# A change to a kernel

A Trainium2 kernel in raw Bass. Each change is traced through the code before it is run; then its result is given, and at the end why.

## The inputs

From the reference program:

~~~python
kernel_name = 'mk_perceiver_d2_seqx_r8_4ee57b'
~~~

The reference program's inputs, by name, type and shape:

~~~text
x: float32 [16, 64, 256]
ctx_512: float32 [16, 128, 64]
L0_xattn_Wq: float32 [2048, 256]
L0_xattn_w_kc_q: float32 [16, 128, 192]
L0_xattn_w_kc_kv: float32 [16, 128, 64]
L0_xattn_W_qr: float32 [16, 192, 64]
L0_xattn_W_kr: float32 [16, 64, 64]
L0_xattn_Wo: float32 [256, 2048]
L0_attn_c_attn_w: float32 [256, 768]
L0_attn_c_attn_b: float32 [768]
L0_attn_c_proj_w: float32 [256, 256]
L0_attn_c_proj_b: float32 [256]
L0_attn_cam_gate: float32 [128]
L0_attn_cam_w0: float32 [1]
L0_attn_cam_w1: float32 [1]
L0_ffn_w_gate: float32 [1024, 256]
L0_ffn_w_up: float32 [1024, 256]
L0_ffn_w_down: float32 [256, 1024]
L0_ffn_ln_weight: float32 [1024]
L1_xattn_Wq: float32 [2048, 256]
L1_xattn_w_kc_q: float32 [16, 128, 192]
L1_xattn_w_kc_kv: float32 [16, 128, 64]
L1_xattn_W_qr: float32 [16, 192, 64]
L1_xattn_W_kr: float32 [16, 64, 64]
L1_xattn_Wo: float32 [256, 2048]
L1_attn_W_Q: float32 [16, 256, 128]
L1_attn_b_Q: float32 [16, 128]
L1_attn_W_K: float32 [16, 256, 128]
L1_attn_b_K: float32 [16, 128]
L1_attn_W_V: float32 [16, 256, 128]
L1_attn_b_V: float32 [16, 128]
L1_attn_W_O: float32 [16, 128, 256]
L1_attn_b_O: float32 [256]
L1_ffn_w_gating: float32 [2, 256, 1024]
L1_ffn_w_linear: float32 [1024, 256]
~~~

## The kernel

This version passes the check below. Parts that the changes do not touch are left out, as marked.

~~~python
from contextlib import ExitStack
import numpy as np
import concourse.bass as bass
from concourse import mybir
ALU = mybir.AluOpType
ACT = mybir.ActivationFunctionType
AX = mybir.AxisListType
F32 = mybir.dt.float32
F16 = mybir.dt.float16
BF16 = mybir.dt.bfloat16
F8 = mybir.dt.float8e4
P = 128
B, S, D = 16, 64, 256
L, DC, DCQ, R, K = 128, 64, 192, 64, 128
H = 16
PAIRS = H // 2
TILES = B * S // P
CC = D // P
TH = TILES // 2
# ... lines 20 to 26 left out
BIG = 3.0e38
# ... lines 28 to 31 left out
def wait(eng, sem, value):
    if isinstance(value, int) and value <= 0:
        return
    eng.wait_ge(sem, value)
def settle(eng, n, passed):
    if not isinstance(n, int):
        eng.sem_inc(passed)
def accumulate(nc, out, factors):
    last = len(factors) - 1
    for n, (lhs, rhs) in enumerate(factors):
        mm = nc.tensor.matmul(out, lhs, rhs, start=(n == 0), stop=(n == last))
    return mm
def split_factors(hi, lo, other_hi, other_lo):
    return [(hi, other_hi), (hi, other_lo), (lo, other_hi)]
# ... lines 46 to 48 left out
    normed, turned = g.sem(f"{tag}_normed"), g.sem(f"{tag}_turned")
# ... lines 50 to 61 left out
        rows = slice(*groups[q])
# ... lines 63 to 66 left out
        rows = slice(*groups[q])
# ... lines 68 to 75 left out
    def transpose(pe, k):
        pe.wait_ge(normed, 2 * k + 2)
        wait(pe, hi_done if store else lo_done, k - 1)
        for j in range(2):
            for c in range(CC):
                mm = nc.tensor.transpose(turn[k % 2][:, c, j, :], m.all_xn[:, 2 * k + j, c * P:(c + 1) * P],
                                         m.ident[:])
        mm.then_inc(turned, 1)
# ... lines 84 to 113 left out
    ln.statistics, ln.scale, ln.lows = statistics, scale, lows
# ... lines 115 to 132 left out
        for out, first, table in ((m.kv2[:, :, 0, :], kv[:], cos),
                                  (crossed[:, :, 0:hd], kv[:, :, hd:DC], sin[:, :, 0:hd]),
                                  (crossed[:, :, hd:DC], kv[:, :, 0:hd], sin[:, :, hd:DC])):
# ... lines 136 to 141 left out
    bank = [g.bank[k][:] for k in (6, 7)]
# ... lines 143 to 175 left out
    HD = P // 2
    def high(act, n, u, half):
        act.wait_ge(done, products * (2 * n + half + 1))
        src = g.bank[first_bank + half][:].rearrange("p (b s) -> p b s", b=BH)
# ... lines 180 to 184 left out
        src = g.bank[first_bank + half][:].rearrange("p (b s) -> p b s", b=BH)
# ... lines 186 to 194 left out
    raw = own.enter_context(nc.sbuf_tensor("raw_attn", [P, CC, 3 * D], F32))
    loaded, stepped = g.sem("attn_loaded"), g.sem("attn_stepped")
    def load(eng):
        eng.dma_start(raw[:], a["l0_attn_w"]).then_inc(loaded, 16)
        for dst, name in ((m.attn_proj, "l0_proj_w"), (m.qk_bias, "l0_qk_bias"), (m.cam_gate, "l0_gate_vec")):
            eng.dma_start(dst[:], a[name]).then_inc(g.l0_loaded, 16)
        for dst, name in ((m.v_bias, "l0_v_bias"), (m.proj_bias, "l0_proj_bias"), (m.cam_w0, "l0_w0"),
                          (m.cam_w1, "l0_w1"), (m.ln_weight, "l0_ln_weight")):
            n = dst.shape[1]
            eng.dma_start(dst[:], a[name].rearrange("(a n) -> a n", a=1).broadcast_to([P, n]))\
                .then_inc(g.l0_loaded, 16)
        eng.dma_start(m.mask[:], a["pair_mask"]).then_inc(g.l0_loaded, 16)
        eng.dma_start(m.ident_h[:], a["ident_h"]).then_inc(g.l0_loaded, 16)
# ... lines 208 to 214 left out
    prep.load, prep.split = load, split
# ... lines 216 to 223 left out
    inverse = own.enter_context(nc.sbuf_tensor("ffn_inverse", [P, 3], F32))
# ... lines 225 to 242 left out
        after(nc.gpsimd.tensor_tensor(out=inverse[:], in0=m.ffn_mean[:], in1=minus_one[:], op=ALU.pow))
# ... lines 244 to 256 left out
        def sb(name, shape, dt):
            return own.enter_context(nc.sbuf_tensor(name, shape, dt))
# ... lines 259 to 265 left out
        loaded = [g.sem(f"p0_loaded{u}") for u in range(2)]
# ... lines 267 to 282 left out
        block = own.enter_context(nc.Block())
# ... lines 284 to 297 left out
            def step(n, u, i, more):
                wait(sp, m_done, n - 1)
                wait(sp, o_done, n - 1)
                for dst, name in ((wqr, "l0_wqr"), (wkr, "l0_wkr"), (wkcq, "l0_wkcq"), (wq, "l0_wq"),
                                  (wkv, "l0_wkv"), (wo, "l0_wo")):
                    sp.dma_start(dst[u][:], a[name][n]).then_inc(loaded[u], 16)
                if isinstance(n, int) and n == 1:
                    keys.sync(sp)
                    prep.load(sp)
# ... lines 307 to 350 left out
            def step(n, u, i, more):
                v = 1 - u
                if more:
                    multiply_a(n + 1, v, i + u)
                project(n, u, 0)
                if more:
                    multiply_b(n + 1, v)
                    multiply_o(n + 1, v)
                    multiply_m(n + 1, v)
                project(n, u, 1)
                if isinstance(n, int) and n in KEY_GROUPS:
                    keys.tensor(pe, KEY_GROUPS[n])
# ... lines 363 to 386 left out
            def step(n, u, i, more):
                v = 1 - u
                if more:
                    keep_a(n + 1)
                lat.high(act, n, u, 0)
                if more:
                    keep_b(n + 1)
                    keep_o(n + 1)
                    keep_m(n + 1, v)
                lat.high(act, n, u, 1)
                if isinstance(n, int) and n in KEY_GROUPS:
                    keys.scalar(act, KEY_GROUPS[n])
# ... lines 399 to 410 left out
            def step(n, u, i, more):
                lat.low(dve, n, u, 0)
                if more:
                    keep_m(n + 1, 1 - u)
                lat.low(dve, n, u, 1)
                if isinstance(n, int) and n in KEY_GROUPS:
                    keys.vector(dve, KEY_GROUPS[n])
# ... lines 418 to 425 left out
        def sb(name, shape, dt):
            return own.enter_context(nc.sbuf_tensor(f"{tag}_{name}", shape, dt))
        probs = [sb(f"probs{u}", [P, PAIRS, L], F32) for u in range(2)]
        probs_t = [sb(f"probs_t{u}", [P, PAIRS, P], F32) for u in range(2)]
        keys = [sb(f"keys{u}", [P, DC], F32) for u in range(2)]
        ctx_t = sb("ctx_t", [P, PAIRS, 2, S], F32)
        neg_max = [sb(f"neg_max{u}", [P, PAIRS], F32) for u in range(2)]
        total = [sb(f"total{u}", [P, PAIRS], F32) for u in range(2)]
        inverse = [sb(f"inverse{u}", [P, PAIRS], F32) for u in range(2)]
        scored, maxed, exped = g.sem(f"{tag}_scored"), g.sem(f"{tag}_maxed"), g.sem(f"{tag}_exped")
        inverted, normed = g.sem(f"{tag}_inverted"), g.sem(f"{tag}_normed")
        turned, turn_kept = g.sem(f"{tag}_turned"), g.sem(f"{tag}_turn_kept")
        keys_kept, mixed, mix_kept = g.sem(f"{tag}_keys"), g.sem(f"{tag}_mixed"), g.sem(f"{tag}_mix_kept")
        out_done, added = g.sem(f"{tag}_out"), g.sem(f"{tag}_added")
        ln = normalise_steps(nc, g, f"{tag}_ln", groups=((0, TH), (TH, TILES - 1), (TILES - 1, TILES)))
        score_bank = [g.bank[k][:].rearrange("p (n l) -> p n l", n=HP) for k in (0, 1)]
        turn_bank = [g.bank[k][:].rearrange("p (n l) -> p n l", n=HP) for k in (2, 3)]
        mix_bank, out_bank = [g.bank[4][:], g.bank[6][:]], g.bank[5][:, 0:D]
        block = own.enter_context(nc.Block())
# ... lines 445 to 448 left out
        def tile_loop(eng, step, after=lambda i: None):
# ... lines 450 to 502 left out
            def step(i, head, middle, tail):
                for u in range(2):
                    j = 2 * i + u
                    if head:
                        for q in range(2):
                            act.wait_ge(maxed, 2 * j + q + 1)
                            wait(act, turned, 2 * j + q - 3)
                            for n in range(q * HP, (q + 1) * HP):
                                e = nc.scalar.activation(probs[u][:, n, :], score_bank[q][:, n - q * HP, :],
                                                         ACT.Exp, bias=neg_max[u][:, n:n + 1],
                                                         accum_out=total[u][:, n:n + 1])
                            e.then_inc(exped, 1)
# ... lines 515 to 518 left out
            def step(i, head, middle, tail):
                for u in range(2):
                    j = 2 * i + u
                    if head:
                        wait(pool, mixed, j - 1)
                        nc.gpsimd.tensor_copy(keys[u][:], m.kv2[:, j, 0, :]).then_inc(keys_kept, 1)
                    if head:
                        for q in range(2):
                            at = slice(q * HP, (q + 1) * HP)
                            pool.wait_ge(inverted, 2 * j + q + 1)
                            nc.gpsimd.tensor_tensor(
                                out=probs[u][:, at, :], in0=probs[u][:, at, :],
                                in1=inverse[u][:, at].unsqueeze(2).broadcast_to([P, HP, L]),
                                op=ALU.mult).then_inc(normed, 1)
# ... lines 533 to 584 left out
def self_attention_cam(nc, g):
    m = g.m
    SCALE = 1.0 / float(np.sqrt(D // H))
    with ExitStack() as own:
        def sb(name, shape, dt=F32):
            return own.enter_context(nc.sbuf_tensor(f"sa_{name}", shape, dt))
        qk = [sb(f"qk{u}", [P, 4, P]) for u in range(2)]
        v = [sb(f"v{u}", [P, D]) for u in range(2)]
        masked = [sb(f"masked{w}", [P, P]) for w in range(2)]
        probs = [sb(f"probs{w}", [P, P]) for w in range(2)]
        probs_t = [sb(f"probs_t{w}", [P, P]) for w in range(2)]
        neg_max = [sb(f"neg_max{w}", [P, 1]) for w in range(2)]
        total = [sb(f"total{w}", [P, 1]) for w in range(2)]
        inverse = [sb(f"inverse{w}", [P, 1]) for w in range(2)]
# ... lines 599 to 601 left out
        qk_done, v_done = g.sem("sa_qk_done"), g.sem("sa_v_done")
        qk_kept, v_kept = g.sem("sa_qk_kept"), g.sem("sa_v_kept")
        scored = [g.sem(f"sa_scored{w}") for w in range(2)]
        maxed = [g.sem(f"sa_maxed{w}") for w in range(2)]
        exped = [g.sem(f"sa_exped{w}") for w in range(2)]
        inverted = [g.sem(f"sa_inverted{w}") for w in range(2)]
        normed = [g.sem(f"sa_normed{w}") for w in range(2)]
        turned = [g.sem(f"sa_turned{w}") for w in range(2)]
        turn_kept = [g.sem(f"sa_turn_kept{w}") for w in range(2)]
        cam_done, cam_tanh, cam_kept = g.sem("sa_cam_done"), g.sem("sa_cam_tanh"), g.sem("sa_cam_kept")
        mixed, mix_kept = g.sem("sa_mixed"), g.sem("sa_mix_kept")
        out_done, added, biased = g.sem("sa_out"), g.sem("sa_added"), g.sem("sa_biased")
        weighed = g.sem("sa_weighed")
        qk_bank = g.bank[0][:].rearrange("p (k n) -> p k n", k=4)
        v_bank, out_bank = g.bank[1][:, 0:D], g.bank[5][:, 0:D]
        score_bank = [g.bank[2][:, w * P:(w + 1) * P] for w in range(2)]
        turn_bank = [g.bank[3][:, 0:P], g.bank[6][:, 0:P]]
        cam_bank = g.bank[4][:, 0:P]
        mix_bank = g.bank[7][:, 0:D].rearrange("p (c n) -> p c n", c=CC)
        prep = ternary_weight_steps(nc, g, own)
        block = own.enter_context(nc.Block())
# ... lines 623 to 701 left out
        def _(act):
# ... lines 703 to 715 left out
            def step(i, u, head, tail, ahead):
# ... lines 717 to 725 left out
                if head:
                    act.wait_ge(cam_done, i + 1)
                    wait(act, scored[1], i - 1)
                    nc.scalar.activation(cam[u][:], cam_bank, ACT.Tanh,
                                         scale=m.cam_gate[:]).then_inc(cam_tanh, 1)
# ... lines 731 to 797 left out
def ternary_ffn(nc, g):
    m = g.m
    FT, TWOS = FFN // P, TILES // 2
    with ExitStack() as own:
        def sb(name, shape, dt=F32):
            return own.enter_context(nc.sbuf_tensor(f"tf_{name}", shape, dt))
# ... lines 804 to 822 left out
        down_done, added = g.sem("tf_down"), g.sem("tf_added")
# ... lines 824 to 828 left out
        block = own.enter_context(nc.Block())
# ... lines 830 to 888 left out
        def _(act):
# ... lines 890 to 892 left out
            def silu(t):
                for q in range(2):
                    act.wait_ge(gated, 2 * t + q + 1)
                    wait(act, multiplied, 2 * (t - 2) + q + 1)
                    nc.scalar.activation(gate[t % 2][:, q, :], gate_bank[q], ACT.Silu,
                                         scale=gate_scale[:, t:t + 1]).then_inc(silued, 1)
# ... lines 899 to 902 left out
            def sum_squares(t):
                act.wait_ge(multiplied, 2 * t + 2)
                wait(act, squared, t)
                nc.scalar.activation(square[:], h[t // 2 % 2][:, t % 2, :], ACT.Square,
                                     accum_out=squares[:, t:t + 1]).then_inc(squared, 1)
# ... lines 908 to 918 left out
        def _(dve):
# ... lines 920 to 981 left out
            def add(t):
# ... lines 983 to 1012 left out
def cross_project_rotary(nc, g):
    m, a = g.m, g.a
    NCH = 2 * DCQ // P
    with ExitStack() as own:
        def sb(name, shape, dt=F32):
            return own.enter_context(nc.sbuf_tensor(f"r1_{name}", shape, dt))
# ... lines 1019 to 1027 left out
        loaded = g.r1_loaded
        tables, cleared = g.sem("r1_tables"), g.sem("r1_cleared")
# ... lines 1030 to 1039 left out
        LOADS, HD = 6, P // 2
        BLOCKS = ((0, 0, P, 0), (1, 0, HD, 0), (1, HD, P, 1), (2, 0, P, 1))
        ln = normalise_steps(nc, g, "ln1")
        block = own.enter_context(nc.Block())
# ... lines 1044 to 1050 left out
            def step(n, u, i, more):
                for k in range(STEPS):
                    pool.wait_ge(turned_high, STEPS * n + k + 1)
                    wait(pool, big_used, STEPS * n + k - 2)
                    nc.gpsimd.tensor_tensor(out=turned_lo[k % NCH][:], in0=turned_q[k % NCH][:],
                                            in1=turned_hi[k % NCH][:], op=ALU.subtract).then_inc(turned_low, 1)
# ... lines 1057 to 1061 left out
            def step(n, u, i, more):
                if isinstance(n, int) and n < 2:
                    return
                sp.wait_ge(g_done, n - 1)
                sp.wait_ge(a_done, n - 1)
                sp.wait_ge(o_done, n - 1)
                load_rotary_pair(nc, g, sp, n, u)
            pair_loop(sp, step)
        @block.tensor
        def _(pe):
# ... lines 1072 to 1080 left out
            def multiply_a(n, u):
                wait(pe, a_kept, n)
                for k in range(2):
                    at = k * DCQ // 2
# ... lines 1085 to 1096 left out
            def big(n, u, k):
                half, c = k // NCH, k % NCH
# ... lines 1099 to 1101 left out
                factors = []
                for q in range(CC):
                    xs = [x[:, q, half * TH:(half + 1) * TH, :] for x in (m.xt_hi, m.xt_lo)]
# ... lines 1105 to 1107 left out
            def fold(n, u, k):
                half, c = k // NCH, k % NCH
# ... lines 1110 to 1112 left out
                factors = []
# ... lines 1114 to 1145 left out
        def _(act):
# ... lines 1147 to 1160 left out
            def keep_o(n):
                act.wait_ge(o_done, n + 1)
                nc.scalar.activation(m.out_mat[:, n, :], o_bank, ACT.Copy).then_inc(o_kept, 1)
            def high(n, k):
                act.wait_ge(rotated, STEPS * n + k + 1)
                wait(act, big_used, STEPS * n + k - 2)
                nc.scalar.activation(turned_hi[k % NCH][:], turned_q[k % NCH][:],
                                     ACT.Copy).then_inc(turned_high, 1)
            def step(n, u, i, more):
                v = 1 - u
                for k in range(STEPS):
                    high(n, k)
                    if k == 1 and not (isinstance(n, int) and n == 0):
                        lat.high(act, n - 1, v, 1)
                    if more and k == 2:
                        keep_g(n + 1, v)
                    if more and k == 3:
                        keep_a(n + 1, v)
                    if k == 4:
                        lat.high(act, n, u, 0)
                        if more:
                            keep_o(n + 1)
# ... lines 1183 to 1189 left out
        def _(dve):
            def keep_g(n, u):
                for c in range(CC):
                    dve.wait_ge(g_hi, CC * n + c + 1)
                    ins = nc.vector.tensor_tensor(big_lo[u][:, c, :], g_bank[c], big_hi[u][:, c, :],
                                                  ALU.subtract)
                ins.then_inc(g_lo, 1)
            def keep_a(n, u):
                dve.wait_ge(a_hi, n + 1)
                for c, lo, hi, h in BLOCKS:
                    cols = slice(h * DC, (h + 1) * DC)
                    ins = nc.vector.tensor_tensor(fold_lo[u][lo:hi, :, c, cols], a_bank[lo:hi, :, c, :],
                                                  fold_hi[u][lo:hi, :, c, cols], ALU.subtract)
                ins.then_inc(a_kept, 1)
            def rotate(n, k):
                dve.wait_ge(big_done, STEPS * n + k + 1)
                wait(dve, turned_low, STEPS * n + k - 2)
                src = big_bank[k % 2][:].rearrange("p (b s) -> p b s", b=BH)
                for w, table in enumerate((qcos, qsin)):
                    ins = nc.vector.tensor_tensor(
                        turned_q[k % NCH][:, w, :].rearrange("p (b s) -> p b s", b=BH), src,
                        table[:, k % NCH, :].unsqueeze(1).broadcast_to([P, BH, S]), ALU.mult)
                ins.then_inc(rotated, 1)
            def step(n, u, i, more):
                v = 1 - u
                for k in range(STEPS):
                    rotate(n, k)
                    if k == 1 and not (isinstance(n, int) and n == 0):
                        lat.low(dve, n - 1, v, 1)
                    if more and k == 2:
                        keep_g(n + 1, v)
                    if more and k == 3:
                        keep_a(n + 1, v)
                lat.low(dve, n, u, 0)
            for q in range(2):
                ln.statistics(dve, q)
            for q in range(2):
                ln.scale(dve, q)
# ... lines 1228 to 1230 left out
            dve.wait_ge(tables, 32)
            pair_loop(dve, step)
            lat.low(dve, PAIRS - 1, 1, 1)
def load_rotary_attention(nc, g, eng):
    m, a = g.m, g.a
    for v in range(2):
        eng.dma_start(m.ra_raw[v][:], a["l1_attn_w"][v]).then_inc(g.ra_loaded[v], 16)
        eng.dma_start(m.ra_bias[v][:], a["l1_attn_b"][v]).then_inc(g.ra_bias_loaded[v], 16)
        eng.dma_start(m.ra_v_bias[v][:], a["l1_attn_bv"][v]).then_inc(g.ra_v_bias_loaded[v], 16)
    for dst, name in ((m.ra_cos, "rcos"), (m.ra_sin, "rsin"), (m.ra_mask, "causal_mask")):
        eng.dma_start(dst[:], a[name]).then_inc(g.ra_tables, 16)
    eng.dma_start(m.ra_out_bias[:], a["l1_attn_bo"].rearrange("(a n) -> a n", a=1).broadcast_to([P, D]))\
        .then_inc(g.ra_tables, 16)
    eng.dma_start(m.ra_wo[:], a["l1_attn_wo"]).then_inc(g.ra_wo_loaded, 16)
def self_attention_rotary(nc, g):
# ... lines 1246 to 1251 stand in the diff
        raw, bias, v_bias, wo = m.ra_raw, m.ra_bias, m.ra_v_bias, m.ra_wo
        cos, sin, mask, out_bias = m.ra_cos, m.ra_sin, m.ra_mask, m.ra_out_bias
        w_hi = [sb(f"w_hi{v}", [P, 3, CC, P], F16) for v in range(2)]
# ... lines 1255 to 1266 stand in the diff
        inverse = [sb(f"inverse{f}", [P, TH]) for f in range(2)]
        loaded, bias_loaded, v_bias_loaded, tables = g.ra_loaded, g.ra_bias_loaded, g.ra_v_bias_loaded, g.ra_tables
        biased, w_split = g.sem("ra_biased"), g.sem("ra_split")
# ... lines 1270 to 1333 stand in the diff
                                        op=ALU.subtract).then_inc(w_split, 1)
            split_low(0, 0)
            pool.wait_ge(tables, 64)
# ... lines 1337 to 1343 stand in the diff
                    for k in range(2):
                        pool.wait_ge(crossing, 2 * n + k + 1)
                        nc.gpsimd.tensor_tensor(out=direct[e][k][:], in0=direct[e][k][:],
                                                in1=crossed[k][:], op=ALU.add).then_inc(roped, 1)
# ... lines 1348 to 1358 stand in the diff
                    nc.gpsimd.tensor_tensor(out=wo_lo[:, heads, :], in0=wo[:, heads, :], in1=wo_hi[:, heads, :],
                                            op=ALU.subtract).then_inc(wo_low, 1)
# ... lines 1361 to 1444 stand in the diff
                    for t in range(TH):
                        ins = nc.scalar.activation(probs[1 - e][:, t, :], masked[1 - e][:, t, :], ACT.Exp,
                                                   bias=neg_max[1 - e][:, t:t + 1], scale=-1.0,
                                                   accum_out=total[1 - e][:, t:t + 1])
                    ins.then_inc(exped, 1)
                if project:
                    act.wait_ge(v_done, n + 1)
                    wait(act, mixed, n - 3)
# ... lines 1453 to 1463 stand in the diff
                    nc.scalar.activation(wo_hi[:, heads, :], wo[:, heads, :], ACT.Copy).then_inc(wo_high, 1)
            split_high(0, 0, 1)
# ... lines 1466 to 1473 stand in the diff
                src = qk_bank[k][:].rearrange("p (b s) -> p b s", b=BH)
                for dst, lo, out_lo, table, rows in (
                        (direct[e][k], 0, 0, cos, P), (crossed[k], HD, 0, sin, HD),
# ... lines 1477 to 1512 stand in the diff
                    dve.wait_ge(exped, n)
                    wait(dve, normed, n - 2)
# ... lines 1515 to 1522 stand in the diff
def gated_ffn_fp8(nc, g):
    m, a = g.m, g.a
    FT = FFN // P
    with ExitStack() as own:
        def sb(name, shape, dt=F32):
            return own.enter_context(nc.sbuf_tensor(f"gf_{name}", shape, dt))
        w8 = [sb("gate_w8", [P, CC, FFN], F8), sb("up_w8", [P, CC, FFN], F8), sb("down_w8", [P, FT, D], F8)]
        x8 = sb("x8", [P, CC, TILES, P], F8)
        gate = [sb(f"gate{q}", [P, 512], BF16) for q in range(2)]
        gate_act = [sb(f"gate_act{u}", [P, 2, 512], BF16) for u in range(2)]
        up = [sb(f"up{u}", [P, 2, 512], BF16) for u in range(2)]
        h = [sb(f"h{u}", [P, 2, 512], BF16) for u in range(2)]
# ... lines 1535 to 1540 left out
        down_done, down_kept, added = g.sem("gf_down"), g.sem("gf_down_kept"), g.sem("gf_added")
        stored = g.sem("gf_stored")
        def store_x8(turn, k):
            return nc.scalar.activation(x8[:, :, 2 * k:2 * k + 2, :], turn, ACT.Copy, saturate=False)
# ... lines 1545 to 1549 left out
        block = own.enter_context(nc.Block())
# ... lines 1551 to 1556 left out
        def _(sp):
            def step(i, u):
                if has(i, 4):
                    sp.wait_ge(added, i - 3)
                    sp.dma_start(a["out"].rearrange("(t p) d -> t p d", p=P)[i - 4], m.x[:, i - 4, :])\
                        .then_inc(stored, 16)
# ... lines 1563 to 1597 left out
        def _(act):
            def step(i, u):
                v = 1 - u
                if has(i, 0):
                    for q in range(2):
                        act.wait_ge(upped, 2 * i + q + 1)
                        wait(act, multiplied, 2 * (i - 2) + q + 1)
                        nc.scalar.activation(up[u][:, q, :], up_bank[q], ACT.Copy).then_inc(up_kept, 1)
                        act.wait_ge(gate_kept, 2 * i + q + 1)
                        nc.scalar.activation(gate_act[u][:, q, :], gate[q][:],
                                             ACT.Gelu_apprx_tanh).then_inc(gelued, 1)
                if has(i, 3):
                    act.wait_ge(down_done, i - 2)
                    wait(act, added, i - 4)
                    nc.scalar.activation(down[v][:], down_bank, ACT.Copy).then_inc(down_kept, 1)
# ... lines 1613 to 1645 left out
def build_program(nc, a):
    with ExitStack() as ctx:
        def sb(name, shape, dt=F32):
            return ctx.enter_context(nc.sbuf_tensor(name, shape, dt))
        bank = [ctx.enter_context(nc.psum_tensor(f"bank{k}", [P, 512], F32)) for k in range(8)]
        m = Fields()
        m.x = sb("x_res", [P, TILES, D])
        m.xt_hi, m.xt_lo = sb("xt_hi", [P, CC, TILES, P], F16), sb("xt_lo", [P, CC, TILES, P], F16)
        m.kcos, m.ksin = sb("kcos_sb", [P, DC]), sb("ksin_sb", [P, DC])
        m.ident, m.ident_h = sb("ident_sb", [P, P]), sb("ident_h_sb", [P, P], BF16)
# ... lines 1656 to 1668 left out
        g.m, g.a, g.bank = m, a, bank
        layer_sems = []
        def sem(name):
            layer_sems.append(nc.alloc_semaphore(name=name))
            return layer_sems[-1]
        g.sem = sem
        g.fixed = g.sem("fixed")
        g.passed = ctx.enter_context(nc.semaphore("passed"))
# ... lines 1677 to 1679 left out
        g.ra_v_bias_loaded = [ctx.enter_context(nc.semaphore(f"ra_v_bias_loaded{v}")) for v in range(2)]
        g.ra_tables, g.ra_wo_loaded = (ctx.enter_context(nc.semaphore(f"ra_{n}")) for n in ("tables", "wo_loaded"))
        g.gf_loaded = ctx.enter_context(nc.semaphore("gf_loaded"))
        with ExitStack() as layer:
            def lb(name, shape, dt=F32):
                return layer.enter_context(nc.sbuf_tensor(f"l0_{name}", shape, dt))
# ... lines 1686 to 1695 left out
            m.q_stack = layer.enter_context(nc.sbuf_tensor("l0_q_stack", [P, B, H, S], F16))
# ... lines 1697 to 1705 left out
        m.ra_bias, m.ra_v_bias = ([sb(f"ra_{n}{v}", [P, w]) for v in range(2)] for n, w in (("bias", 2), ("v_bias", 1)))
        m.ra_cos, m.ra_sin, m.ra_mask = sb("ra_cos", [P, S]), sb("ra_sin", [P, S]), sb("ra_mask", [P, P])
        m.ra_out_bias, m.ra_wo = sb("ra_out_bias", [P, D]), sb("ra_wo", [P, H, D])
        with ExitStack() as layer:
            m.q_stack = layer.enter_context(nc.sbuf_tensor("l1_q_stack", [P, B, H, S], F16))
# ... lines 1711 to 1716 left out
def shape_tables():
    def angles(n, dim):
        inv = (1.0 / np.float32(10000.0) ** (np.arange(0, dim, 2, dtype=np.float32) / np.float32(dim)))
        return np.arange(n, dtype=np.float32)[:, None] * inv.astype(np.float32)[None, :]
    half = DC // 2
    block = np.arange(P) // S
    pair_mask = np.where(block[:, None] == block[None, :], 0.0, -1e30).astype(np.float32)
    kv = np.repeat(angles(L, DC), 2, axis=1)
    ksin = np.sin(kv)
    ksin[:, :half] *= -1.0
    feature = np.arange(2 * DCQ) % DCQ
    q = np.repeat(angles(S, DCQ), 2, axis=1)
    qsin = np.roll(np.sin(q), DCQ // 2, axis=1)
    qsin[:, DCQ // 2:] *= -1.0
    qcos, qsin = (t.astype(np.float32)[:, feature].T.reshape(-1, P, S).transpose(1, 0, 2)
                  for t in (np.cos(q), qsin))
    r = np.concatenate([angles(S, P)] * 2, axis=1).T
# ... lines 1734 to 1741 stand in the diff
            "ident": np.eye(P, dtype=np.float32), "pair_mask": pair_mask,
            "ident_h": np.eye(P, dtype=mybir.dt.np(BF16)), "kcos": np.cos(kv).astype(np.float32),
            "ksin": ksin.astype(np.float32)}
def chunks(w):
    w = np.asarray(w)
    return w.reshape(-1, P, w.shape[1]).transpose(1, 0, 2)
def laid_out(inputs):
    arrays = {}
    def put(name, a):
        arrays[name] = np.ascontiguousarray(a)
    put("x", np.asarray(inputs["x"]).reshape(B * S, D))
    put("ctx", np.asarray(inputs["ctx_512"]))
# ... lines 1754 to 1763 left out
    bias = np.asarray(inputs["L0_attn_c_attn_b"])
    put("l0_qk_bias", bias[:2 * D].reshape(4, P).T)
    put("l0_v_bias", bias[2 * D:])
# ... lines 1767 to 1806 left out
~~~

## The check

Each version is built for the chip and then run in the instruction-level simulator with its race detector on. The run must end, and the outputs must be finite and agree with the reference within bounds. A version can fail by a data race, a semaphore race, a deadlock, NaN or inf, wrong values, a read of memory that it has not written, or a refusal by the build. The simulator fills memory that was never written with NaN and refuses most reads of bytes that still belong to an earlier tile.

## Change 1, to the kernel above

~~~diff
--- before.py
+++ after.py
@@ -1246,6 +1246,7 @@
     m, a = g.m, g.a
     SCALE = 1.0 / float(np.sqrt(P))
     HD = P // 2
+    TP = TH // 2
     with ExitStack() as own:
         def sb(name, shape, dt=F32):
             return own.enter_context(nc.sbuf_tensor(f"ra_{name}", shape, dt))
@@ -1255,12 +1256,12 @@
         w_lo = [sb(f"w_lo{v}", [P, 3, CC, P], F16) for v in range(2)]
         direct = [[sb(f"direct{f}{k}", [P, TH, P]) for k in range(2)] for f in range(2)]
         crossed = [sb(f"crossed{k}", [P, TH, P]) for k in range(2)]
-        v_sb = [sb(f"v{f}", [P, TH, P]) for f in range(4)]
-        masked = [sb(f"masked{f}", [P, TH, P]) for f in range(2)]
-        probs = [sb(f"probs{f}", [P, TH, P]) for f in range(2)]
-        probs_t = sb("probs_t", [P, TH, P])
-        z_hi = [sb(f"z_hi{f}", [P, TH, P], F16) for f in range(2)]
-        z_lo = [sb(f"z_lo{f}", [P, TH, P], F16) for f in range(2)]
+        v_sb = [sb(f"v{f}", [P, TP, 2, P]) for f in range(4)]
+        masked = [sb(f"masked{f}", [P, TH, S]) for f in range(2)]
+        probs = [sb(f"probs{f}", [P, TH, S]) for f in range(2)]
+        probs_t = sb("probs_t", [P, TP, 2, 2, S])
+        z_hi = [sb(f"z_hi{f}", [P, TP, 2, 2, S], F16) for f in range(2)]
+        z_lo = [sb(f"z_lo{f}", [P, TP, 2, 2, S], F16) for f in range(2)]
         wo_hi, wo_lo = sb("wo_hi", [P, H, D], F16), sb("wo_lo", [P, H, D], F16)
         neg_max = [sb(f"neg_max{f}", [P, TH]) for f in range(2)]
         total = [sb(f"total{f}", [P, TH]) for f in range(2)]
@@ -1270,64 +1271,62 @@
         w_high = g.sem("ra_w_high")
         qk_done, v_done, v_kept = g.sem("ra_qk_done"), g.sem("ra_v_done"), g.sem("ra_v_kept")
         crossing, roped = g.sem("ra_crossing"), g.sem("ra_roped")
-        scored, maxed, exped = g.sem("ra_scored"), g.sem("ra_maxed"), g.sem("ra_exped")
+        scored, limited, maxed = g.sem("ra_scored"), g.sem("ra_limited"), g.sem("ra_maxed")
+        exped = g.sem("ra_exped")
         inverted, normed = g.sem("ra_inverted"), g.sem("ra_normed")
-        turned, turn_kept = g.sem("ra_turned"), g.sem("ra_turn_kept")
+        turned, turn_kept, cleared = g.sem("ra_turned"), g.sem("ra_turn_kept"), g.sem("ra_cleared")
         mixed, z_high, mix_kept = g.sem("ra_mixed"), g.sem("ra_z_high"), g.sem("ra_mix_kept")
         wo_high, wo_low = g.sem("ra_wo_high"), g.sem("ra_wo_low")
         HQ = H // 4
-        out_done, added = g.sem("ra_out"), g.sem("ra_added")
+        summed, added = g.sem("ra_summed"), g.sem("ra_added")
         qk_bank = [g.bank[0], g.bank[1]]
-        v_bank = g.bank[2][:].rearrange("p (t n) -> p t n", t=TH)
-        score_bank = g.bank[3][:].rearrange("p (t n) -> p t n", t=TH)
-        turn_bank = g.bank[4][:].rearrange("p (t n) -> p t n", t=TH)
+        v_bank = g.bank[2][:].rearrange("p (a b n) -> p a b n", a=TP, b=2)
+        score_bank = g.bank[3][:, 0:TH * S].rearrange("p (t n) -> p t n", t=TH)
+        turn_bank = g.bank[4][:, 0:TH * S]
         mix_bank = g.bank[5][:]
         out_bank = [g.bank[k][:].rearrange("p (t n) -> p t n", t=2) for k in (6, 7)]
         block = own.enter_context(nc.Block())
         UNITS = 2 * H
         def unit_loop(eng, step):
             for n in range(4):
-                step(n, n % 4, 0)
-            with eng.Fori(1, UNITS // 4 - 1) as i:
+                step(n, n % 4, 0, 0)
+            with eng.Fori(1, H // 4) as i:
                 for f in range(4):
-                    step(4 * i + f, f, i)
-            for n in range(UNITS - 4, UNITS + 3):
-                step(n, n % 4, n // 4)
+                    step(4 * i + f, f, i, 0)
+            for n in range(H, H + 4):
+                step(n, n % 4, n // 4, 1)
+            with eng.Fori(H // 4 + 1, UNITS // 4) as i:
+                for f in range(4):
+                    step(4 * i + f, f, i, 1)
+            for n in range(UNITS, UNITS + 3):
+                step(n, n % 4, n // 4, 1)
         def stages(n):
             if not isinstance(n, int):
                 return True, True, True, True
             return n < UNITS, 1 <= n <= UNITS, 2 <= n <= UNITS + 1, n >= 3
         @block.sync
         def _(sp):
-            def load(h, v):
+            def load(n, v, head):
                 w = 1 - v
-                if not isinstance(h, int) or h < H:
+                if not isinstance(n, int) or n < UNITS:
                     sp.wait_ge(loaded[v], 16)
-                    sp.wait_ge(w_split, h - 1)
-                    sp.dma_start(raw[v][:], a["l1_attn_w"][h]).then_inc(loaded[v], 16)
-                if not isinstance(h, int) or 3 <= h <= H:
+                    sp.wait_ge(w_split, n - 1)
+                    sp.dma_start(raw[v][:], a["l1_attn_w"][head(0)]).then_inc(loaded[v], 16)
+                if not isinstance(n, int) or 3 <= n <= UNITS:
                     sp.wait_ge(bias_loaded[w], 16)
-                    sp.wait_ge(crossing, 4 * (h - 2))
-                    sp.dma_start(bias[w][:], a["l1_attn_b"][h - 1]).then_inc(bias_loaded[w], 16)
-                if not isinstance(h, int) or h >= 4:
+                    sp.wait_ge(crossing, 2 * n - 4)
+                    sp.dma_start(bias[w][:], a["l1_attn_b"][head(1)]).then_inc(bias_loaded[w], 16)
+                if not isinstance(n, int) or n >= 4:
                     sp.wait_ge(v_bias_loaded[v], 16)
-                    sp.wait_ge(mix_kept, 2 * (h - 3))
-                    sp.dma_start(v_bias[v][:], a["l1_attn_bv"][h - 2]).then_inc(v_bias_loaded[v], 16)
-            for h in (2, 3):
-                load(h, h % 2)
-            with sp.Fori(2, H // 2) as i:
-                for v in range(2):
-                    load(2 * i + v, v)
-            for h in (H, H + 1):
-                load(h, h % 2)
+                    sp.wait_ge(mix_kept, n - 3)
+                    sp.dma_start(v_bias[v][:], a["l1_attn_bv"][head(2)]).then_inc(v_bias_loaded[v], 16)
+            for n in range(2, UNITS + 2):
+                load(n, n % 2, lambda behind: (n - behind) % H)
             for k, name in enumerate(("l1_gate", "l1_up", "l1_down")):
                 sp.dma_start(m.gf_raw[:, k, :], a[name]).then_inc(g.gf_loaded, 16)
-        def next_head(n, f, i):
-            if f % 2 or (isinstance(n, int) and n // 2 + 1 >= H):
-                return None
-            return (2 * i + 1, 1, i + 1) if f == 0 else (2 * i + 2, 0, i + 2)
         @block.gpsimd
         def _(pool):
+            nc.gpsimd.memset(probs_t[:], 0.0).then_inc(cleared, 1)
             def split_low(h, v):
                 pool.wait_ge(w_high, h + 1)
                 nc.gpsimd.tensor_tensor(out=w_lo[v][:], in0=raw[v][:], in1=w_hi[v][:],
@@ -1337,7 +1336,7 @@
             nc.gpsimd.tensor_tensor(out=m.x[:], in0=m.x[:],
                                     in1=out_bias[:].unsqueeze(1).broadcast_to([P, TILES, D]),
                                     op=ALU.add).then_inc(biased, 1)
-            def step(n, f, i):
+            def step(n, f, i, half):
                 project, score, mix, out = stages(n)
                 e = f % 2
                 if project:
@@ -1348,11 +1347,10 @@
                 if score:
                     pool.wait_ge(inverted, n)
                     nc.gpsimd.tensor_tensor(out=probs[1 - e][:], in0=probs[1 - e][:],
-                                            in1=inverse[1 - e][:].unsqueeze(2).broadcast_to([P, TH, P]),
+                                            in1=inverse[1 - e][:].unsqueeze(2).broadcast_to([P, TH, S]),
                                             op=ALU.mult).then_inc(normed, 1)
-                following = next_head(n, f, i)
-                if following:
-                    split_low(*following[:2])
+                if not isinstance(n, int) or n + 1 < UNITS:
+                    split_low(n + 1, 1 - e)
                 if isinstance(n, int) and n < 4:
                     heads = slice(n * HQ, (n + 1) * HQ)
                     pool.wait_ge(wo_high, n + 1)
@@ -1361,84 +1359,99 @@
             unit_loop(pool, step)
         @block.tensor
         def _(pe):
-            def project_to(n, v, rows, k):
+            def project_to(n, e, rows, k):
                 wait(pe, crossing, 2 * n + k - 1)
                 factors = []
                 for c in range(CC):
                     xs = [x[:, c, rows, :] for x in (m.xt_hi, m.xt_lo)]
-                    factors += split_factors(w_hi[v][:, k, c, :], w_lo[v][:, k, c, :], *xs)
+                    factors += split_factors(w_hi[e][:, k, c, :], w_lo[e][:, k, c, :], *xs)
                 accumulate(nc, qk_bank[k][:], factors).then_inc(qk_done, 1)
-            def step(n, f, i):
+            def output(n, e, half):
+                pe.wait_ge(mix_kept, n - 2)
+                pe.wait_ge(wo_low, 1 if isinstance(n, int) and n < 4 else 4)
+                first, last = (isinstance(n, int) and (n - 3) % H == at for at in (0, H - 1))
+                if first:
+                    wait(pe, added, 2 * (n // H))
+                head = (n - 3) % H if isinstance(n, int) else n - 3 - half * H
+                for q in range(TP):
+                    for k in range(2):
+                        hi, lo = (z[1 - e][:, q, :, k, :] for z in (z_hi, z_lo))
+                        factors = split_factors(hi, lo, wo_hi[:, head, :], wo_lo[:, head, :])
+                        for j, (lhs, rhs) in enumerate(factors):
+                            mm = nc.tensor.matmul(out_bank[q][:, k, :], lhs, rhs,
+                                                  start=(first and k == 0 and j == 0),
+                                                  stop=(last and j == len(factors) - 1), skip_group_check=True)
+                mm.then_inc(summed, 1)
+            def step(n, f, i, half):
                 project, score, mix, out = stages(n)
-                e, v = f % 2, f // 2
-                rows = slice(e * TH, (e + 1) * TH)
+                e = f % 2
+                rows = slice(half * TH, (half + 1) * TH)
                 if project:
-                    if e == 0:
-                        pe.wait_ge(w_split, 2 * i + v + 1)
-                    project_to(n, v, rows, 0)
+                    pe.wait_ge(w_split, n + 1)
+                    project_to(n, e, rows, 0)
                 if score:
                     pe.wait_ge(roped, 2 * n)
-                    wait(pe, maxed, n - 1)
+                    wait(pe, limited, n - 1)
                     for t in range(TH):
-                        mm = nc.tensor.matmul(score_bank[:, t, :], direct[1 - e][0][:, t, :],
-                                              direct[1 - e][1][:, t, :], start=True, stop=True)
+                        for b in range(2):
+                            at = slice(b * S, (b + 1) * S)
+                            mm = nc.tensor.matmul(score_bank[at, t, :], direct[1 - e][0][:, t, at],
+                                                  direct[1 - e][1][:, t, at], start=True, stop=True)
                     mm.then_inc(scored, 1)
                 if project:
-                    project_to(n, v, rows, 1)
+                    project_to(n, e, rows, 1)
                 if mix:
                     pe.wait_ge(normed, n - 1)
                     wait(pe, turn_kept, n - 2)
-                    for t in range(TH):
-                        mm = nc.tensor.transpose(turn_bank[:, t, :], probs[e][:, t, :], m.ident[:])
+                    for q in range(TP):
+                        mm = nc.tensor.transpose(turn_bank[:, q * P:(q + 1) * P],
+                                                 probs[e][:, 2 * q:2 * q + 2, :].rearrange("p t n -> p (t n)"),
+                                                 m.ident[:])
                     mm.then_inc(turned, 1)
                 if out:
-                    pe.wait_ge(mix_kept, n - 2)
-                    pe.wait_ge(wo_low, 1 if isinstance(n, int) and n < 4 else 4)
-                    head = out_head(n, f, i)
-                    for q in range(2):
-                        wait(pe, added, 2 * (n - 4) + q + 1)
-                        for t in range(2):
-                            mm = accumulate(nc, out_bank[q][:, t, :], split_factors(
-                                z_hi[1 - e][:, 2 * q + t, :], z_lo[1 - e][:, 2 * q + t, :],
-                                wo_hi[:, head, :], wo_lo[:, head, :]))
-                        mm.then_inc(out_done, 1)
+                    output(n, e, half)
                 if project:
                     wait(pe, v_kept, n)
-                    for t in range(TH):
-                        factors = []
-                        for c in range(CC):
-                            xs = [x[:, c, e * TH + t, :] for x in (m.xt_hi, m.xt_lo)]
-                            factors += split_factors(*xs, w_hi[v][:, 2, c, :], w_lo[v][:, 2, c, :])
-                        mm = accumulate(nc, v_bank[:, t, :], factors)
+                    for q in range(TP):
+                        for b in range(2):
+                            tiles = slice(half * TH + 2 * q, half * TH + 2 * q + 2)
+                            factors = []
+                            for c in range(CC):
+                                xs = [x[:, c, tiles, b * S:(b + 1) * S] for x in (m.xt_hi, m.xt_lo)]
+                                factors += split_factors(*xs, w_hi[e][:, 2, c, :], w_lo[e][:, 2, c, :])
+                            mm = accumulate(nc, v_bank[:, q, b, :], factors)
                     mm.then_inc(v_done, 1)
                 if mix:
                     pe.wait_ge(turn_kept, n - 1)
                     wait(pe, mix_kept, n - 2)
-                    for t in range(TH):
-                        mm = nc.tensor.matmul(mix_bank[:, t * P:(t + 1) * P], v_sb[(f + 2) % 4][:, t, :],
-                                              probs_t[:, t, :], start=True, stop=True)
+                    for q in range(TP):
+                        for b in range(2):
+                            at = (2 * q + b) * P
+                            mm = nc.tensor.matmul(mix_bank[:, at:at + P], v_sb[(f + 2) % 4][:, q, b, :],
+                                                  probs_t[:, q, b, :, :].rearrange("p k s -> p (k s)"),
+                                                  start=True, stop=True)
                     mm.then_inc(mixed, 1)
-            def out_head(n, f, i):
-                if isinstance(n, int):
-                    return (n - 3) // 2
-                return 2 * i - 1 + (f - 1) // 2 if f else 2 * i - 2
             unit_loop(pe, step)
         @block.scalar
         def _(act):
+            act.wait_ge(cleared, 1)
             def split_high(h, v, trips):
                 act.wait_ge(loaded[v], 16 * trips)
-                wait(act, v_done, 2 * (h - 1))
+                wait(act, v_done, h - 1)
                 nc.scalar.activation(w_hi[v][:], raw[v][:], ACT.Copy).then_inc(w_high, 1)
-            def step(n, f, i):
+            def step(n, f, i, half):
                 project, score, mix, out = stages(n)
                 e = f % 2
-                following = next_head(n, f, i)
-                if following:
-                    split_high(*following)
+                if not isinstance(n, int) or n + 1 < UNITS:
+                    split_high(n + 1, 1 - e, 2 * i + (f + 1) // 2 + 1)
                 if mix:
                     act.wait_ge(turned, n - 1)
                     wait(act, mixed, n - 2)
-                    nc.scalar.activation(probs_t[:], turn_bank, ACT.Copy).then_inc(turn_kept, 1)
+                    for k in range(2):
+                        at = slice(k * HD, (k + 1) * HD)
+                        ins = nc.scalar.activation(probs_t[at, :, :, k, :].rearrange("p a b s -> p (a b) s"),
+                                                   turn_bank[at].rearrange("p (a s) -> p a s", a=TH), ACT.Copy)
+                    ins.then_inc(turn_kept, 1)
                 if score:
                     act.wait_ge(maxed, n)
                     wait(act, turned, n - 2)
@@ -1453,11 +1466,10 @@
                     nc.scalar.activation(v_sb[f][:], v_bank, ACT.Copy).then_inc(v_kept, 1)
                 if mix:
                     act.wait_ge(mixed, n - 1)
-                    wait(act, out_done, 2 * (n - 3))
-                    v, heads = ((f + 2) % 4) // 2, i + (1 if f >= 2 else 0)
-                    act.wait_ge(v_bias_loaded[v], 16 * heads)
-                    nc.scalar.activation(z_hi[e][:], mix_bank.rearrange("p (t n) -> p t n", t=TH),
-                                         ACT.Identity, bias=v_bias[v][:]).then_inc(z_high, 1)
+                    wait(act, summed, n - 3)
+                    act.wait_ge(v_bias_loaded[e], 16 * (2 * i + f // 2))
+                    nc.scalar.activation(z_hi[e][:].rearrange("p a b k s -> p (a b k s)"), mix_bank,
+                                         ACT.Identity, bias=v_bias[e][:]).then_inc(z_high, 1)
                 if isinstance(n, int) and n < 4:
                     act.wait_ge(g.ra_wo_loaded, 16)
                     heads = slice(n * HQ, (n + 1) * HQ)
@@ -1466,8 +1478,8 @@
             unit_loop(act, step)
         @block.vector
         def _(dve):
-            def rope(n, e, v, i, k):
-                dve.wait_ge(bias_loaded[v], 16 * (i + 1))
+            def rope(n, e, trips, k):
+                dve.wait_ge(bias_loaded[e], 16 * trips)
                 dve.wait_ge(qk_done, 2 * n + k + 1)
                 wait(dve, scored, n - 1)
                 wait(dve, roped, 2 * n + k - 1)
@@ -1477,36 +1489,31 @@
                         (crossed[k], 0, HD, sin, HD)):
                     ins = nc.vector.scalar_tensor_tensor(
                         dst[out_lo:out_lo + rows].rearrange("p t (b s) -> p (t b) s", b=2),
-                        src[lo:lo + rows], bias[v][lo:lo + rows, k:k + 1],
+                        src[lo:lo + rows], bias[e][lo:lo + rows, k:k + 1],
                         table[lo:lo + rows].unsqueeze(1).broadcast_to([rows, BH, S]),
                         ALU.add, ALU.mult)
                 ins.then_inc(crossing, 1)
-            def step(n, f, i):
+            def step(n, f, i, half):
                 project, score, mix, out = stages(n)
-                e, v = f % 2, f // 2
+                e = f % 2
                 if project:
-                    rope(n, e, v, i, 0)
+                    rope(n, e, 2 * i + f // 2 + 1, 0)
                 if score:
-                    for t in range(TH):
-                        if t == 0:
-                            wait(dve, exped, n - 2)
-                            dve.wait_ge(tables, 64)
-                            dve.wait_ge(scored, n)
-                            settle(dve, n, g.passed)
-                        ins = nc.vector.tensor_tensor_reduce(
-                            out=masked[1 - e][:, t, :], in0=score_bank[:, t, :], in1=mask[:],
-                            scale=-SCALE, scalar=BIG, op0=ALU.add, op1=ALU.min,
-                            accum_out=neg_max[1 - e][:, t:t + 1])
-                    ins.then_inc(maxed, 1)
+                    wait(dve, exped, n - 2)
+                    dve.wait_ge(tables, 64)
+                    dve.wait_ge(scored, n)
+                    nc.vector.scalar_tensor_tensor(masked[1 - e][:], score_bank, -SCALE,
+                                                   mask[:, 0:S].unsqueeze(1).broadcast_to([P, TH, S]),
+                                                   ALU.mult, ALU.add).then_inc(limited, 1)
+                    dve.wait_ge(limited, n)
+                    nc.vector.tensor_reduce(neg_max[1 - e][:], masked[1 - e][:], AX.X, ALU.min).then_inc(maxed, 1)
                 if project:
-                    rope(n, e, v, i, 1)
-                if out:
-                    u = 1 - e
-                    for q in range(2):
-                        dve.wait_ge(biased, 1)
-                        dve.wait_ge(out_done, 2 * (n - 3) + q + 1)
-                        at = slice(u * TH + 2 * q, u * TH + 2 * q + 2)
-                        wait(dve, added, 2 * (n - 4) + q + 1)
+                    rope(n, e, 2 * i + f // 2 + 1, 1)
+                if isinstance(n, int) and n >= 3 and (n - 3) % H == H - 1:
+                    dve.wait_ge(biased, 1)
+                    dve.wait_ge(summed, n - 2)
+                    for q in range(TP):
+                        at = slice((n - 3) // H * TH + 2 * q, (n - 3) // H * TH + 2 * q + 2)
                         nc.vector.tensor_tensor(m.x[:, at, :], m.x[:, at, :], out_bank[q],
                                                 ALU.add).then_inc(added, 1)
                 if score:
@@ -1515,8 +1522,8 @@
                     nc.vector.reciprocal(inverse[1 - e][:], total[1 - e][:]).then_inc(inverted, 1)
                 if mix:
                     dve.wait_ge(z_high, n - 1)
-                    nc.vector.scalar_tensor_tensor(z_lo[e][:], mix_bank.rearrange("p (t n) -> p t n", t=TH),
-                                                   v_bias[((f + 2) % 4) // 2][:], z_hi[e][:],
+                    nc.vector.scalar_tensor_tensor(z_lo[e][:].rearrange("p a b k s -> p (a b k s)"), mix_bank,
+                                                   v_bias[e][:], z_hi[e][:].rearrange("p a b k s -> p (a b k s)"),
                                                    ALU.add, ALU.subtract).then_inc(mix_kept, 1)
             dve.wait_ge(tables, 64)
             unit_loop(dve, step)
@@ -1734,8 +1741,7 @@
     rsin = np.sin(r)
     rsin[P // 2:] *= -1.0
     row = np.arange(P)
-    causal = np.where((block[:, None] == block[None, :]) & (row[None, :] <= row[:, None]),
-                      0.0, -1e30).astype(np.float32)
+    causal = np.where(row[None, :] <= (row % S)[:, None], 0.0, 1e30).astype(np.float32)
     return {"qcos": np.ascontiguousarray(qcos), "qsin": np.ascontiguousarray(qsin),
             "rcos": np.ascontiguousarray(np.cos(r)), "rsin": np.ascontiguousarray(rsin),
             "causal_mask": causal,
~~~

### Trace

1. Hunks in order.
- 1246–1264: adds TP = 2; v_sb becomes [P,2,2,128]; masked and probs become [P,4,64]; probs_t, z_hi and z_lo become [P,2,2,2,64].
- 1270 on, semaphores: limited, cleared and summed are new; out_done goes.
- Views: score_bank is bank 3 columns 0:256, turn_bank is bank 4 columns 0:256, v_bank is split (a b n).
- unit_loop: two Fori loops and a `half` argument; a unit is still one head over one half, but all heads of one half now come before the other half.
- sync: `load` goes per unit, unrolled over n = 2..33; next_head is removed.
- gpsimd: memset of probs_t; split_low(n + 1, 1 - e) in each step.
- tensor: output() accumulates heads in banks 6 and 7; scores go per 64-row block; transposes go per pair of tiles; v and mix go per (q, b).
- scalar: split_high per unit, two half-partition copies into probs_t, new v_bias counts.
- vector: scalar_tensor_tensor plus tensor_reduce replace tensor_tensor_reduce; settle goes; m.x is added to only at the last head.
- host: the causal table takes row % S and +1e30.

2. The unit numbering. The old loop ran `Fori(1, UNITS // 4 - 1)` and then `range(UNITS - 4, UNITS + 3)`. With UNITS = 32 that is i = 1..6 (n = 4..27) and then 28, so the upper bound of Fori is exclusive. The new order is n = 0..3, Fori(1,4) for 4..15, 16..19, Fori(5,8) for 20..31, then 32..34. Each n appears once. Units 28..31 now run with a symbolic n, where formerly they were Python ints.

3. Layout of scores and transposes. Does the block form compute the same attention? score_bank[b*64+s, t, s'] takes K = 128 and M = N = 64, with output partitions starting at 0 or 64, which are legal column-tile starts. `probs[e][:, 2*q:2*q+2, :]` is [128, 128], and its transpose lands as (k,s') by (b,s) at columns q*128. The copies put it at probs_t[k half, q, b, k, s]; the merged (a b) has strides 256 and 128, which do merge. The off-diagonal blocks must be zero: `memset(probs_t[:], 0.0).then_inc(cleared, 1)` writes them, and `act.wait_ge(cleared, 1)` precedes ACT's first copy, so PE's read after turn_kept is ordered behind both. v rows are (k,s') for fixed b, which matches the partitions of probs_t. The layout agrees.

4. The memset operand has four free dimensions as declared, but they are contiguous. Whether the builder merges them is not on the page, and the Trainium skill does not say; no finding rests on that.

5. Mask and softmax. masked = score * -SCALE + mask, with the mask 0 or 1e30. The minimum over 64 columns is the negated maximum, and Exp with scale -1 gives 0 on the masked entries. tensor_reduce reads masked after `dve.wait_ge(limited, n)`; limited has counted n by step n, since score starts at n = 1. The Trainium skill's Vector engine page says a same-engine read after write needs a semaphore, and this wait is one. PE's `wait(pe, limited, n - 1)` covers the rewrite of bank 3, since only the first DVE instruction reads it. The removed settle guarded waits in front of tensor_tensor_reduce, which is gone.

6. Output accumulation. At n = 3 and q = 0, the matmul with k = 0, j = 0 has start=True; k = 1 starts without it. The Trainium skill's PSUM page says that first_mm clears the bits of the whole 2 KiB bank, and that a later matmul on clear bits overwrites. So k = 1 begins cleanly, and heads 1..15 add. The head numbers are n = 4..15 giving 1..12, n = 16..18 giving 13..15, n = 19 giving 0, and 20..31 giving 1..12. At n = 18 DVE waits `summed >= 16`; outputs at n = 3..18 number 16. At n = 19 PE waits `added >= 2`, given by the two adds of n = 18. DVE step 18 needs PE's output 18, which needs normed 17 and mix_kept 16, both from DVE step 17. No cycle here.

7. z buffers. z_hi[e] at step n waits summed n-3, which is the output at step n-1 of unit n-4, its last reader. `z[1 - e][:, q, :, k, :]` gives 128 columns (b,s) for tile 2q+k, and out_bank[q][:, k, :] is that tile. Consistent.

8. Loads on sync. raw[v] for unit n waits `w_split >= n - 1`, so unit n-2 has been split. bias for unit n-1 waits crossing 2n-4, so unit n-3 is done. v_bias for unit n-2 waits mix_kept n-3, so unit n-4 is done. ACT's v_bias count is 2i + f//2 = n//2, and unit n-2 is trip n//2. These agree.

9. The weight splits at the end. ACT has
`if not isinstance(n, int) or n + 1 < UNITS:`
`split_high(n + 1, 1 - e, 2 * i + (f + 1) // 2 + 1)`.
First trips: n = 0 calls split_high(1, 1, 1), which waits loaded[1] >= 16; n = 4 (i = 1, f = 0) calls split_high(5, 1, 3), which waits 48, and units 1, 3 and 5 give 48. Does the guard stop at the last unit? By step 2, n = 31 is inside Fori(5,8), with i = 7 and f = 3, and it is symbolic, so the first half of the condition holds. ACT then calls split_high(32, 0, 14 + 2 + 1 = 17) and executes `act.wait_ge(loaded[0], 272)`.

10. Who brings loaded[0] to 272? load_rotary_attention gives 16 for unit 0. The sync loop issues raw loads only under `n < UNITS`, so for v = 0 they come from n = 2, 4, ..., 30: fifteen loads, 240. The total is 256. At n = 32 sync issues no raw load. No other printed line increments g.ra_loaded, and the Fori body is emitted once for all trips, so the wait is really executed on the last trip.

11. What hangs behind it. ACT stops at the top of step 31, before its turn_kept copy, its exp and its v copy. PE in step 31 waits `turn_kept >= 30`, which ACT would give in that step (the count at step n is n-1). DVE waits exped 31, and the pool waits inverted 31. Pool's own `split_low(32, 0)` would also wait w_high 33, which never comes. Step 32 is never reached on these engines, so every schedule ends there.

12. Is a race met earlier? w_hi[v] is rewritten after v_done h-1, which is the last use by unit h-2; w_lo follows through w_high. probs is rewritten after turned n-2. mix_bank is rewritten after mix_kept n-2. None stands open.

13. Weighing. The arithmetic, the PSUM accumulation and the buffer reuse hold. The certain fault is the prefetch of a thirty-third unit: the guard cannot act in a symbolic trip, and moving units 28..31 into the second Fori exposes it. ACT is expected to wait for 272 on a semaphore that ends at 256, so the forecast is a hang late in the rotary attention. The smaller doubt is a build refusal of an operand's dimensions, as with the memset.

Verdict before the run: it deadlocks (chance of passing: 4 in 100).

### Result

The version was refused by the build.

~~~text
AssertionError: matmul: the stationary operand (lhsT) lowers to [[2048, 128], [128, 2], [1, 64]], which must be a [K, M] pattern with exactly one free dimension (got 3 dims including the partition dim); slice or rearrange lhsT so its free dims merge (the compiler back end: "RHS AP can only have one free dimension")
  line 1434, in _: unit_loop(pe, step)
  line 1292, in unit_loop: step(n, n % 4, 0, 0)
  line 1422, in step: mm = accumulate(nc, v_bank[:, q, b, :], factors)
  line 42, in accumulate: mm = nc.tensor.matmul(out, lhs, rhs, start=(n == 0), stop=(n == last))
~~~

## Trying a fix

The refusal concerns v's stationary operand in step 0. `x[:, c, tiles, b * S:(b + 1) * S]` takes 64 columns from each of two tiles 128 apart, hence [128, 2], [1, 64]: two free dimensions that cannot merge. The new `tiles` slice set it off. `output` repeats the slip: `z[1 - e][:, q, :, k, :]` has the same steps, so trace step 7 checked its contents but not its form. A repair must give one-run operands and, if `probs_t` keeps its layout, keep v's rows at (k, s'). Separate M = 64 groups on each partition half do this without another buffer. For z, writing mix columns as (q, k, b, s) makes each tile contiguous and leaves the ACT and DVE accesses flat. Steps 9 to 11 also name a real hang behind the refusal: units 28 to 31 must be Python ints again.

~~~diff
--- before.py
+++ after.py
@@ -1296,8 +1296,8 @@
             for n in range(H, H + 4):
                 step(n, n % 4, n // 4, 1)
-            with eng.Fori(H // 4 + 1, UNITS // 4) as i:
+            with eng.Fori(H // 4 + 1, UNITS // 4 - 1) as i:
                 for f in range(4):
                     step(4 * i + f, f, i, 1)
-            for n in range(UNITS, UNITS + 3):
+            for n in range(UNITS - 4, UNITS + 3):
                 step(n, n % 4, n // 4, 1)
         def stages(n):
@@ -1376,5 +1376,5 @@
                 for q in range(TP):
                     for k in range(2):
-                        hi, lo = (z[1 - e][:, q, :, k, :] for z in (z_hi, z_lo))
+                        hi, lo = (z[1 - e][:, q, k, :, :].rearrange("p b s -> p (b s)") for z in (z_hi, z_lo))
                         factors = split_factors(hi, lo, wo_hi[:, head, :], wo_lo[:, head, :])
                         for j, (lhs, rhs) in enumerate(factors):
@@ -1415,10 +1415,11 @@
                     for q in range(TP):
                         for b in range(2):
-                            tiles = slice(half * TH + 2 * q, half * TH + 2 * q + 2)
-                            factors = []
-                            for c in range(CC):
-                                xs = [x[:, c, tiles, b * S:(b + 1) * S] for x in (m.xt_hi, m.xt_lo)]
-                                factors += split_factors(*xs, w_hi[e][:, 2, c, :], w_lo[e][:, 2, c, :])
-                            mm = accumulate(nc, v_bank[:, q, b, :], factors)
+                            for k in range(2):
+                                tile = half * TH + 2 * q + k
+                                factors = []
+                                for c in range(CC):
+                                    xs = [x[:, c, tile, b * S:(b + 1) * S] for x in (m.xt_hi, m.xt_lo)]
+                                    factors += split_factors(*xs, w_hi[e][:, 2, c, :], w_lo[e][:, 2, c, :])
+                                mm = accumulate(nc, v_bank[k * S:(k + 1) * S, q, b, :], factors)
                     mm.then_inc(v_done, 1)
                 if mix:
@@ -1427,8 +1428,8 @@
                     for q in range(TP):
                         for b in range(2):
-                            at = (2 * q + b) * P
-                            mm = nc.tensor.matmul(mix_bank[:, at:at + P], v_sb[(f + 2) % 4][:, q, b, :],
-                                                  probs_t[:, q, b, :, :].rearrange("p k s -> p (k s)"),
-                                                  start=True, stop=True)
+                            for k in range(2):
+                                at = (2 * q + k) * P + b * S
+                                mm = nc.tensor.matmul(mix_bank[:, at:at + S], v_sb[(f + 2) % 4][:, q, b, :],
+                                                      probs_t[:, q, b, k, :], start=True, stop=True)
                     mm.then_inc(mixed, 1)
             unit_loop(pe, step)
~~~

Every printed stationary operand now has one free run. The v groups close in turn and start at partition 0 or 64; mix writes 64 separate columns each, so no sum crosses a start. The second Fori runs trips 5 and 6; ints 28 to 34 follow, so the split stops at unit 31 and loaded[0] at 256 suffices. Semaphore counts are unchanged. What remains is a later refusal in the untested score, reduction or copy operands, or a race around the removed settle. Chance of passing: 73 in 100.

The patched version passed the check.

The run confirms the legal operands and the end of the program; the patched version was not run on a chip. No run tested the loop hunk alone. The patch cures the fault and keeps the change, at the price of twice as many v and mix matmuls, the v ones with M = 64. "units 28 to 31 must be Python ints again" is too strong: only n = 31 meets a guard that has to fail.

## Why change 1 failed

The deciding rule comes from the message: the stationary operand has exactly one free dimension after lowering. Before the change, v took `x[:, c, e * TH + t, :]` and the output took `z_hi[1 - e][:, 2 * q + t, :]`, whole tiles in one contiguous run of 128, so merging was never in question.

On a chip. The build refuses this version, so no program exists and nothing reaches a chip.

The trace in hindsight. Step 3 is true as arithmetic but stops short. It settled "v rows are (k,s') for fixed b, which matches the partitions of probs_t" and never wrote down the operand that makes those rows, or asked which matmul argument it becomes. Step 7 likewise called the z slice "128 columns (b,s)" and went no further than its contents. Step 4 looked at operand dimensions only for the memset, and step 13 kept that as the smaller doubt. Step 6 is wrong in one detail: `normed` 17 is raised by the pool's step 17, which waits for DVE's `inverted` 17, and not by DVE itself; its finding of no cycle stands.

The hang of steps 9 to 11 recounts correctly on the printed code, but the version with change 1 never ran, since a refusal by the build comes before any execution. The forecast of a hang in step 13 and the verdict "it deadlocks" were therefore false as to the outcome. The patched version ends its second Fori one trip earlier, so the wait for 272 is no longer executed; no run showed that hang by itself.

To carry over. When a change re-slices the stationary operand of a matmul without a `perf_mode`, write its lowered [step, count] list from the tensor's declared shape and check that the free dims merge into one. Do this for every such lhsT before tracing semaphores, because the build checks it first.
